# A change to a kernel

A Trainium2 kernel in raw Bass. Each change is traced through the code before it is run; then its result is given, and at the end why.

## The inputs

The reference program's inputs, by name, type and shape:

~~~text
L0_attn_x: float32 [8, 512, 128]
L0_attn_q_proj_weight: float32 [128, 128]
L0_attn_k_proj_weight: float32 [128, 128]
L0_attn_v_proj_weight: float32 [128, 128]
L0_attn_o_proj_weight: float32 [128, 128]
L0_ffn_router_w: float32 [64, 128]
L0_ffn_e_bias: float32 [64]
L0_ffn_Wg: float32 [64, 128, 64]
L0_ffn_Wu: float32 [64, 128, 64]
L0_ffn_Wd: float32 [64, 64, 128]
L0_ffn_SWg: float32 [128, 128]
L0_ffn_SWu: float32 [128, 128]
L0_ffn_SWd: float32 [128, 128]
~~~

## The kernel

This version passes the check below. Parts that the changes do not touch are left out, as marked.

~~~python
import math
from contextlib import ExitStack
import concourse.bass as bass
from concourse import mybir
F32 = mybir.dt.float32
F32R = mybir.dt.float32r
BF16 = mybir.dt.bfloat16
ALU = mybir.AluOpType
ACT = mybir.ActivationFunctionType
AX_X = mybir.AxisListType.X
P = 128
B, S, D = 8, 512, 128
NH, C = 16, 8
NT = S // P
E, I = 64, 64
PAIRS = E * I // P
SHARED = 0
UNITS = PAIRS + 1
NG = 8
GE = E // NG
TK_STEPS = 20
CONSTS = 5
TOPG = 4
ROUTE_SCALE = 2.5
EPS = 1e-5
HG = 4
GROUPS = NH // HG
RING = 8
STACK_PAIRS = NH // 2
RING_PAIRS = RING // 2
SPLIT_BY_DVE = 3
CHUNKS = 9
PARTS = 3
MAX_PARTS = 2
QK_ROWS = PARTS * PARTS * C
STACK = 96
VW = C + 1
VPAD = NH * VW + 32 - VW
BIG = 3.0e38
FOUND = 1.0e38
HEAD_COLS = 1280
KB_AT = (0, 512, 1024, 896)
ST_PARTS = ((0,), (1, 3), (2,))
MX_PARTS = ((0, 1), (2,), (3,))
HEAD = {'mx': (0.1, 0.43, 0.75), 'st': (0.15, 0.222, 0.7), 'mask': 0.82}
PACKED_HEAD = {'mx': (0.1, 0.28, 0.75), 'st': (0.179, 0.2, 0.6), 'mask': 0.92}
GROUP = {'mn': (-0.22, 0.14), 'mT': 0.42, 'pv': 0.05, 'ot': 0.67, 'on': 0.99}
PACKED_GROUP = {'mn': (-0.22, 0.19), 'mT': 0.42, 'pv': 0.1, 'ot': 0.57, 'on': 1.19}
TAIL = {'attT': 0.45, 'oproj': 1.1, 'ln': (1.25, 1.25, 1.35), 'x1': (2.05, 2.35, 2.65, 2.95), 'x1T': 3.5, 'router': 4.4, 'tk': 4.4, 'coefT': 0.6}
PACKED_TAIL = {'attT': 0.9, 'oproj': 1.437, 'ln': (1.7, 1.7, 1.8), 'x1': (2.641, 2.641, 2.641, 2.641), 'x1T': 3.553, 'router': 4.091, 'tk': 4.091, 'coefT': 0.8}
MOE_EVEN = {'u': 0.513, 'a': 0.25, 'b': 0.763, 'd': 2.813, 'h': 1.6}
MOE_ODD = {'u': 0.65, 'a': 0.15, 'b': 0.658, 'd': 2.95, 'h': 0.9, 'hi': 1.9, 'lo': 2.0}
FINISH = {'fin': 1.95, 'finT': 2.45, 'ln': (2.45, 2.5, 2.75), 'finx': (3.3, 3.6, 3.9, 4.2)}
def attention_places(max_at, st_at, pace, proj_at, stack_at, tail_at, tk_pace, head, group, tail):
    out = [(proj_at - 3.4, "ld", 0), (proj_at, "q", 0), (proj_at + 1, "k", 0), (proj_at + 2, "v", 0),
           (tail_at - 4, "ldtok", 0)]
    for step in range(2):
        out += [(proj_at + 0.5 + 0.4 * step, "qsplit", step), (proj_at + 1.5 + 0.4 * step, "ksplit", step)]
    for g in range(GROUPS):
        last = HG * (g + 1) * pace
        out += [(max_at + last + group["mT"] * pace, "mT", g)]
        out += [(st_at + last + group[kind] * pace, kind, g) for kind in ("pv", "ot", "on")]
        out += [(max_at + last + off * pace, "mn", MAX_PARTS * g + step) for step, off in enumerate(group["mn"])]
    for j in range(STACK_PAIRS):
        at = stack_at[j] if j < RING_PAIRS else st_at + 2 * (j - RING_PAIRS + 1) * pace + stack_at[RING_PAIRS]
        out.append((at, "rs", j))
    for h in range(NH):
        out += [(max_at + (h + off) * pace, "mx", 3 * h + part) for part, off in enumerate(head["mx"])]
        out += [(st_at + (h + off) * pace, "st", 3 * h + part) for part, off in enumerate(head["st"])]
        out.append((st_at + (h + head["mask"]) * pace, "mask", h))
    out += [(tail_at + tail[kind], kind, 0) for kind in ("attT", "oproj", "x1T", "router")]
    out += [(tail_at + at, "x1", t) for t, at in enumerate(tail["x1"])]
    out += [(tail_at + at, "ln", step) for step, at in enumerate(tail["ln"])]
    out += [(tail_at + tail["tk"] + tk_pace * step, "tk", step) for step in range(TK_STEPS)]
    coef_at = tail_at + tail["tk"] + tk_pace * TK_STEPS + tail["coefT"]
    out.append((coef_at, "coefT", 0))
    out += [(max(moe_place("h", UNITS + 2 * j - 3) - UNITS, coef_at) + 0.1, "c", j) for j in range(2)]
    return out
def moe_place(kind, u):
    return u + (MOE_ODD if u % 2 else MOE_EVEN)[kind]
STEADY_ARGS = (-55.75, -46.0, 2, -64.5, (-59.15, -52.9, -49.4, -47.4, 0.3), -10.25, 0.27)
PACKED_ARGS = ((5.5, 10.496, 1.05, -3.25, (2.6, 4.3, 7.839, 10.9, 0.55), 27.773, 0.094), (22.25, 27.5, 1.1, 13.708, (22.25, 24.5, 26.1, 28.35, 0.05), 56.25, 0.22))
STEADY = attention_places(*STEADY_ARGS, HEAD, GROUP, TAIL)
PACKED = {n: attention_places(*args, PACKED_HEAD, PACKED_GROUP, PACKED_TAIL) for n, args in enumerate(PACKED_ARGS)}
BEYOND = 3.558
WEIGHT_LOADS = (-5.881, -4.25, -0.25, 2.9, 5.15, 6.8, 8.95, 12.296, 15.45)
WEIGHT_SPLITS = (-0.861, 2.046, 5.9, 6.7, 9.03, 9.15, 9.249, 15.9, 15.949)
def split_down(u):
    return u % 2 == 1
def moe_places():
    out = []
    for u in range(UNITS):
        if split_down(u):
            out += [(moe_place("hi", u), "hi", u), (moe_place("lo", u), "lo", u)]
        out += [(u, "g", u)] + [(moe_place(kind, u), kind, u) for kind in ("u", "a", "b", "d")]
        if u != SHARED:
            out.append((moe_place("h", u), "h", u))
    for j in range(2, PAIRS // 2):
        out.append((moe_place("h", 2 * j - 2) + 0.05, "c", j))
    out += [(UNITS + FINISH[kind], kind, 0) for kind in ("fin", "finT")]
    out += [(UNITS + at, "finx", t) for t, at in enumerate(FINISH["finx"])]
    out += [(UNITS + at, "ln", 3 + step) for step, at in enumerate(FINISH["ln"])]
    return out
def order(first_step, last_step, batches):
    out = []
    for n in batches:
        for at, kind, i in STEADY:
            if first_step <= math.floor(n + max((at - BEYOND) / UNITS, -2)) <= last_step:
                out.append((n * UNITS + at, kind, n, i))
        if first_step <= n <= last_step:
            out += [(n * UNITS + at, kind, n, i) for at, kind, i in moe_places()]
    return [(kind, n, i) for _, kind, n, i in sorted(out, key=lambda x: x[0])]
def prologue_order():
    here = set(order(-2, -1, range(B)))
    out = [(at, kind, n, i) for n in PACKED for at, kind, i in PACKED[n] if (kind, n, i) in here]
    assert len(out) == len(here)
    out += [(at, "wld", 0, j) for j, at in enumerate(WEIGHT_LOADS)]
    out += [(at, "chunk", 0, j) for j, at in enumerate(WEIGHT_SPLITS)]
    return [(kind, n, i) for _, kind, n, i in sorted(out, key=lambda x: x[0])]
FILL = dict(mx=1, st=1, tk=1)
FILL_BEFORE, FILL_START = 8, 24
BANK_SM = ("q", "k", "v", "mx", "mT")
BANK_O = ("pv", "ot", "attT", "oproj", "x1T", "router", "coefT", "finT")
LN = ("oproj", "finT")
class Segment:
    def __init__(self, tasks):
        self.tasks = tasks
        self.numbers = {}
        for kinds in (BANK_SM, BANK_O, LN, ("q", "k")) + tuple((k,) for k in {t[0] for t in tasks}):
            here = [t for t in tasks if t[0] in kinds]
            self.numbers[kinds] = {t: n + 1 for n, t in enumerate(here)}
    def nth(self, kinds, task):
        return self.numbers.get(kinds, {}).get(task, 0)
    def last(self, kinds, task):
        here = [t for t in self.tasks[:self.tasks.index(task)] if t[0] in kinds]
        return here[-1] if here else None
    def total(self, kinds):
        return len(self.numbers.get(kinds, {}))
def build(nc, x, xT, wqT, wkT, wvT, woT, rwT, bias, Wg, Wu, Wd, SWgu, SWd, ident, causal, out):
    x_tok = x.rearrange("(b t p) d -> b p t d", t=NT, p=P)
    out_tok = out.rearrange("(b t p) d -> b p t d", t=NT, p=P)
    q_rows_dram = nc.dram_tensor("q_rows_dram", [2, PARTS, PARTS, C, NH, S], BF16).ap()
    k_rows_dram = nc.dram_tensor("k_rows_dram", [2, PARTS, PARTS, C, NH, S], BF16).ap()
    coef_dram = nc.dram_tensor("coef_dram", [2, E, S], F32).ap()
    ALL = Segment(prologue_order() + order(0, B - 1, range(B)))
    with ExitStack() as ctx:
        def sb(name, shape, dt=F32):
            return ctx.enter_context(nc.sbuf_tensor(name, shape, dt))
        def bank(name):
            return ctx.enter_context(nc.psum_tensor(name, [P, 512], F32))
        def sem(name):
            return ctx.enter_context(nc.semaphore(name))
# ... lines 153 to 176 left out
        probs = sb("probs", [P, HG, HEAD_COLS])
# ... lines 178 to 205 left out
        hid = sb("hid", [P, 3, S])
        hid_hi, hid_lo = sb("hid_hi", [P, S], F32R), sb("hid_lo", [P, S], F32R)
        coef_b = sb("coef_b", [P, 2, 2, S])
        out_sb = sb("out_sb", [P, NT, D])
        acc, pg, pu, ob = bank("acc"), bank("pg"), bank("pu"), bank("ob")
        sm_bank = bank("sm0"), bank("sm1")
        st_bank = bank("st0"), bank("st1")
# ... lines 213 to 215 left out
        ob_full, ob_free = sem("ob_full"), sem("ob_free")
# ... lines 217 to 220 left out
        maxparts_done = sem("maxparts_done")
        maxrows_in = [sem(f"maxrows_in{g}") for g in range(GROUPS)]
        st_full, exp_done = sem("st_full"), sem("exp_done")
        probs_ready = sem("probs_ready")
        var_done, rstd_done = sem("var_done"), sem("rstd_done")
        x1hi_done, coef_done = sem("x1hi_done"), sem("coef_done")
        coef_stored = sem("coef_stored")
        c_in = [sem(f"c_in{j}") for j in range(2)]
        g_full, u_full, d_full = sem("g_full"), sem("u_full"), sem("d_full")
        tanh_done, a_done, b_done = sem("tanh_done"), sem("a_done"), sem("b_done")
        h_done = sem("h_done")
        hidhi_done = sem("hidhi_done")
        low_done = sem("low_done")
        acc_free = sem("acc_free")
        out_ready, out_stored = sem("out_ready"), sem("out_stored")
        dve_step = sem("dve_step")
        wq_in, wkv_in = sem("wq_in"), sem("wkv_in")
        w_in = sem("w_in")
        id_in = sem("id_in")
        split_in = [sem(f"split_in{j}") for j in range(5)]
        hi_done = sem("hi_done")
        lo_done = sem("lo_done")
        waiting_free = sem("waiting_free")
        zero_done = sem("zero_done")
        filler_done = sem("filler_done")
        const_done = sem("const_done")
        wide, narrow = E * I // 2, E * I // 4
        waiting = probs[:, :, :].rearrange("p h c -> p (h c)")
        coef_flat = coef_b[:, :, :, :].rearrange("p a j t -> p (a j t)")
        chunks = [(SWgu, sgu_hi[:, :], sgu_lo[:, :], hid[:, 0, 0:2 * P], 0),
                  (Wg[:, 0:wide], wg_hi[:, 0:wide], wg_lo[:, 0:wide], waiting[:, 0:wide], 1),
                  (Wu[:, 0:wide], wu_hi[:, 0:wide], wu_lo[:, 0:wide], waiting[:, wide:2 * wide], 2)]
        for src, hi, lo, parts in ((Wg, wg_hi, wg_lo, (2, 3)), (Wu, wu_hi, wu_lo, (2, 3)), (Wd, wd_hi, wd_lo, (0, 1))):
            for part in parts:
                cols, half = slice(part * narrow, (part + 1) * narrow), part % 2
# ... lines 256 to 258 left out
        small = [(wo_sb, woT), (rw_sb, rwT), (bias_sb, bias.unsqueeze(0).to_broadcast([P, E])),
                 (sd_sb, SWd), (wd_sb, Wd[:, PAIRS // 2 * D:])]
        block = ctx.enter_context(nc.Block())
        def after(eng, seg, s, kinds, task, per=1):
            n = seg.nth(kinds, task)
            if n:
                eng.wait_ge(s, n * per)
        def bank_free(eng, seg, s, kinds, task, banks=1):
            n = seg.nth(kinds, task) - banks
            if n > 0:
                eng.wait_ge(s, n)
        def sm_of(seg, task):
            return sm_bank[seg.nth(BANK_SM, task) % 2]
        def for_dve(task):
            return task in (("lo", B - 1, UNITS - 2), ("h", B - 1, UNITS - 1))
        def group_nth(seg, kind, n, g):
            return sum(t[0] == kind and t[2] == g and t[1] <= n for t in seg.tasks)
        def ring_nth(seg, n, j):
            return sum(t[0] == "rs" and t[2] % RING_PAIRS == j % RING_PAIRS and (t[1], t[2]) <= (n, j)
                       for t in seg.tasks)
        @block.sync
        def _(sp):
            sp.dma_start(wq_sb[:, :], wqT).then_inc(wq_in, 16)
            def store_part(kind, par, p):
                dst = q_rows_dram[par, p] if kind == "q" else k_rows_dram[par, :, p]
                sp.dma_start(dst.rearrange("o c h t -> (c h) o t"),
                             qk_parts[:, kind == "k", p, :].unsqueeze(1).to_broadcast([P, PARTS, S]))\
                    .then_inc(parts_stored, 16)
            def tasks(seg):
                for kind, n, i in seg.tasks:
# ... lines 289 to 307 left out
                    if kind == "q" and n == 0:
                        sp.dma_start(id_sb[:, :], ident).then_inc(id_in, 16)
                        sp.dma_start(hid[:, 1, :], causal).then_inc(id_in, 16)
                    if kind == "rs" and (n, i) == (0, 1):
                        for dst, src in small:
# ... lines 313 to 326 left out
                    if kind == "rs":
                        after(sp, seg, parts_stored, ("q", "k"), ("k", n, 0), 16 * PARTS)
                        before = (n, i - RING_PAIRS) if i >= RING_PAIRS else (n - 1, i + STACK_PAIRS - RING_PAIRS)
                        after(sp, seg, st_full, ("st",), ("st", before[0], 3 * 2 * (before[1] + 1) - 1))
                        hs, j = slice(2 * i, 2 * i + 2), i % RING_PAIRS
                        for stack, dram in ((q_stack, q_rows_dram), (k_stack, k_rows_dram)):
                            sp.dma_start(stack[0:QK_ROWS, 2 * j:2 * j + 2, :],
                                         dram[par, :, :, :, hs].rearrange("a b c h t -> (a b c) h t"))\
                                .then_inc(stacked[j], 16)
                    if kind == "mT":
                        after(sp, seg, sm_free, BANK_SM, (kind, n, i))
                        dst = q_stack[QK_ROWS:QK_ROWS + MAX_PARTS, HG * i % RING:HG * i % RING + HG, :]
                        sp.dma_start(dst.rearrange("p h (t q) -> p (h t) q", q=P), max_rows[:, :])\
                            .then_inc(maxrows_in[i], 16)
                    if kind == "coefT":
                        after(sp, seg, ob_free, BANK_O, task)
                        sp.dma_start(coef_dram[par], coef_T[:, :]).then_inc(coef_stored, 16)
                    if kind == "c":
                        after(sp, seg, coef_stored, ("coefT",), ("coefT", n, 0), 16)
                        before = ("h", n, 2 * i - 2) if i >= 2 else ("h", n - 1, UNITS - 3 + 2 * i)
                        after(sp, seg, h_done, ("h",), before)
                        src = coef_dram[par, 4 * i:4 * i + 4].rearrange("(e j) t -> e (j t)", e=2)
                        sp.dma_start(coef_b[:, i % 2, :, :].rearrange("p j t -> p (j t)"),
                                     src.unsqueeze(0).to_broadcast([I, 2, 2 * S])).then_inc(c_in[i % 2], 16)
                    if kind == "finx" and i == NT - 1:
                        after(sp, seg, out_ready, ("finx",), (kind, n, i))
                        sp.dma_start(out_tok[n], out_sb[:, :, :]).then_inc(out_stored, 16)
            tasks(ALL)
            sp.wait_ge(out_stored, 16 * B)
        @block.tensor
        def _(pe):
# ... lines 358 to 360 left out
            def fill(many):
                for _ in range(many):
                    pe.matmul(acc[:, :], filler[:, 0:P], filler[:, :], start=True, stop=True)
            def split_products(psum, hi, lo, par):
                pe.matmul(psum[:, :], hi, x1_hi[:, par, :], start=True, stop=False)
                pe.matmul(psum[:, :], hi, x1_lo[:, par, :], start=False, stop=False)
                return pe.matmul(psum[:, :], lo, x1_hi[:, par, :], start=False, stop=True)
            def tasks(seg):
                before = None
                for kind, n, i in seg.tasks:
# ... lines 371 to 424 left out
                    if kind == "pv":
                        after(pe, seg, probs_ready, ("mask",), ("mask", n, HG * i + HG - 1))
                        after(pe, seg, sm_free, BANK_SM, ("v", n, 0))
                        for kb in range(NT):
                            wide = S - kb * P
                            for j in range(HG):
                                c0 = (HG * i + j) * VW
                                mm = pe.matmul(ob[32 * j:32 * j + 32, kb * P:S], v_sb[:, par, kb, c0:c0 + 32],
                                               probs[:, j, KB_AT[kb]:KB_AT[kb] + wide],
                                               start=(kb == 0), stop=(kb == NT - 1))
                        mm.then_inc(ob_full, 1)
                    if kind == "ot" or kind == "attT" or kind == "x1T" or kind == "finT":
                        if kind == "x1T":
# ... lines 438 to 440 left out
                        for t in range(NT):
                            src = {"ot": ev[:, t * P:(t + 1) * P], "attT": att[:, t, :],
                                   "x1T": x1[:, par, t, :], "finT": ev[:, t * P:(t + 1) * P]}[kind]
                            mm = pe.transpose(ob[:, t * P:(t + 1) * P], src, id_sb[:, :])
                        mm.then_inc(ob_full, 1)
                    if kind == "oproj" or kind == "router":
                        lhs, rhs, wide = (ev, wo_sb, D) if kind == "oproj" else (x1T, rw_sb, E)
                        for t in range(NT):
                            mm = pe.matmul(ob[:, t * wide:(t + 1) * wide], lhs[:, t * P:(t + 1) * P], rhs[:, :],
                                           start=True, stop=True)
                        mm.then_inc(ob_full, 1)
                    if kind == "coefT":
                        after(pe, seg, coef_done, ("coefT",), task)
                        for t in range(NT):
                            mm = pe.transpose(ob[0:E, t * P:(t + 1) * P], chosen[:, t, :], id_sb[:, :])
                        mm.then_inc(ob_full, 1)
                    if kind == "g":
                        bank_free(pe, seg, a_done, ("g",), task)
                        after(pe, seg, ob_free, BANK_O, ("x1T", n, 0))
                        w = slice((i - 1) * P, i * P)
                        hi, lo = (sgu_hi[:, 0:P], sgu_lo[:, 0:P]) if i == SHARED else (wg_hi[:, w], wg_lo[:, w])
                        split_products(pg, hi, lo, par).then_inc(g_full, 1)
                    if kind == "u":
                        bank_free(pe, seg, b_done, ("u",), task)
                        w = slice((i - 1) * P, i * P)
                        hi, lo = (sgu_hi[:, P:2 * P], sgu_lo[:, P:2 * P]) if i == SHARED else (wu_hi[:, w], wu_lo[:, w])
                        split_products(pu, hi, lo, par).then_inc(u_full, 1)
                    if kind == "d":
                        if i == SHARED:
                            after(pe, seg, acc_free, ("fin",), ("fin", n - 1, 0))
                        first, last = i == 0, i == UNITS - 1
                        if split_down(i):
                            w = slice(i // 2 * D, (i // 2 + 1) * D)
                            after(pe, seg, low_done, ("lo",), ("lo", n, i))
                            pe.matmul(acc[:, :], wd_hi[:, w], hid_hi[:, :], start=first, stop=False)
                            pe.matmul(acc[:, :], wd_hi[:, w], hid_lo[:, :], start=False, stop=False)
                            pe.matmul(acc[:, :], wd_lo[:, w], hid_hi[:, :], start=False, stop=last)\
                                .then_inc(d_full, 1)
                        else:
                            w = sd_sb[:, :] if i == SHARED else wd_sb[:, (i // 2 - 1) * D:i // 2 * D]
                            if i == SHARED:
                                after(pe, seg, b_done, ("b",), ("b", n, i))
                            else:
                                after(pe, seg, h_done, ("h",), ("h", n, i))
                            pe.matmul(acc[:, :], w, hid[:, i % 3, :], start=first, stop=last).then_inc(d_full, 1)
            pe.wait_ge(filler_done, 1)
            fill(FILL_BEFORE)
            tasks(ALL)
        @block.scalar
        def _(act):
            def tasks(seg):
                for kind, n, i in seg.tasks:
                    task = (kind, n, i)
                    par = n % 2
                    if kind == "chunk":
                        _, hi, _, place, at = chunks[i]
                        act.wait_ge(split_in[at], 16 * sum(c[4] == at for c in chunks[:i + 1]))
                        act.activation(hi, place, ACT.Copy).then_inc(hi_done, 1)
                    if kind in ("q", "k"):
                        after(act, seg, sm_full, BANK_SM, task)
                        after(act, seg, parts_stored, ("q", "k"), ("k", n - 1, 0), 16 * PARTS)
                        act.activation(qk_parts[:, kind == "k", 0, :], sm_of(seg, task)[:, :], ACT.Copy)\
                            .then_inc(part1_done, 1)
                    if kind == "st":
                        h, part = divmod(i, 3)
                        after(act, seg, st_full, ("st",), task)
                        if (n, i) == (0, 0):
                            act.wait_ge(waiting_free, SPLIT_BY_DVE)
                        if part == 0 and h % HG == 0:
                            before = ("pv", n, h // HG - 1) if h else ("pv", n - 1, GROUPS - 1)
                            after(act, seg, ob_full, BANK_O, before)
                        wide = sum(S - kb * P for kb in ST_PARTS[part])
                        at = KB_AT[ST_PARTS[part][0]]
                        act.activation(probs[:, h % HG, at:at + wide], st_bank[i % 2][:, 0:wide], ACT.Exp,
                                       scale=C ** -0.5).then_inc(exp_done, 1)
                    if kind in ("pv", "attT"):
                        after(act, seg, ob_full, BANK_O, task)
                        act.activation(ev[:, :], ob[:, :], ACT.Copy).then_inc(ob_free, 1)
                    if kind == "x1T":
                        after(act, seg, ob_full, BANK_O, task)
                        after(act, seg, coef_stored, ("coefT",), ("coefT", n - 1, 0), 16)
                        act.activation(x1T[:, :], ob[:, :], ACT.Copy)
                        after(act, seg, u_full, ("u",), ("u", n - 2, UNITS - 1))
                        act.activation(x1_hi[:, par, :], ob[:, :], ACT.Copy).then_inc(x1hi_done, 1)
                    if kind == "router":
                        after(act, seg, ob_full, BANK_O, task)
                        act.activation(th[:, :, :].rearrange("p t e -> p (t e)"), ob[:, 0:NT * E], ACT.Tanh,
                                       scale=0.5).then_inc(ob_free, 1)
                    if kind == "coefT":
                        after(act, seg, ob_full, BANK_O, task)
                        act.activation(coef_T[:, :], ob[0:E, :], ACT.Copy).then_inc(ob_free, 1)
                    if kind == "g":
                        after(act, seg, g_full, ("g",), task)
                        before = (n, i - 3) if i >= 3 else (n - 1, UNITS + i - 3)
                        if split_down(before[1]):
                            after(act, seg, low_done, ("lo",), ("lo", *before))
                        else:
                            after(act, seg, d_full, ("d",), ("d", *before))
                        act.activation(hid[:, i % 3, :], pg[:, :], ACT.Tanh, scale=0.5).then_inc(tanh_done, 1)
                    if kind == "hi":
                        after(act, seg, h_done, ("h",), ("h", n, i))
                        before = seg.last(("hi",), task)
                        if before:
                            after(act, seg, d_full, ("d",), ("d", *before[1:]))
                        act.activation(hid_hi[:, :], hid[:, i % 3, :], ACT.Copy).then_inc(hidhi_done, 1)
                    if kind == "fin":
                        after(act, seg, d_full, ("d",), ("d", n, UNITS - 1))
                        after(act, seg, ob_full, BANK_O, seg.last(("ot", "oproj", "finT"), task))
                        act.activation(ev[:, :], acc[:, :], ACT.Copy).then_inc(acc_free, 1)
            tasks(ALL)
        @block.gpsimd
        def _(pool):
            pool.memset(k_stack[64:STACK, :, :], 1.0).then_inc(zero_done, 1)
            pool.wait_ge(zero_done, 1)
            pool.memset(v_sb[:, :, :, :], 0.0).then_inc(zero_done, 1)
            def tasks(seg):
                for kind, n, i in seg.tasks:
                    task = (kind, n, i)
                    if kind == "chunk" and i >= SPLIT_BY_DVE:
                        _, hi, lo, place, _ = chunks[i]
                        pool.wait_ge(hi_done, i + 1)
                        pool.tensor_tensor(lo, place, hi.bitcast(F32), ALU.subtract).then_inc(lo_done, 1)
                    if kind == "mask":
                        after(pool, seg, exp_done, ("st",), ("st", n, 3 * i + 2))
                        blocks = probs[:, i % HG, :].rearrange("p (a b) -> p a b", b=P)
                        for diagonal in (blocks[:, 0:5:4, :], blocks[:, 7:9, :]):
                            ins = pool.affine_select(out=diagonal, in_=diagonal, compare_op=ALU.is_ge, fill=0.0,
                                                     base=0, pattern=[[0, 2], [1, P]], channel_multiplier=-1)
                        ins.then_inc(probs_ready, 1)
                    if kind == "ln" and i % 3 == 2:
                        after(pool, seg, var_done, LN, ("oproj" if i == 2 else "finT", n, 0))
                        pool.tensor_tensor(rstd[:, :], var_eps[:, :], half_power[:, :], ALU.pow)\
                            .then_inc(rstd_done, 1)
                    if kind == "h" and not for_dve(task):
                        after(pool, seg, b_done, ("b",), ("b", n, i))
                        half, j = divmod(i - 1, 2)
                        many = sum(t[0] == "c" and (t[1], t[2]) <= (n, half) and t[2] % 2 == half % 2
                                   for t in seg.tasks)
                        if many and seg.nth(("c",), ("c", n, half)):
                            pool.wait_ge(c_in[half % 2], 16 * many)
                        pool.tensor_tensor(hid[:, i % 3, :], hid[:, i % 3, :], coef_b[:, half % 2, j, :], ALU.mult)\
                            .then_inc(h_done, 1)
                    if kind == "lo" and not for_dve(task):
                        after(pool, seg, hidhi_done, ("hi",), ("hi", n, i))
                        pool.tensor_tensor(hid_lo[:, :], hid[:, i % 3, :], hid_hi[:, :].bitcast(F32),
                                           ALU.subtract).then_inc(low_done, 1)
            tasks(ALL)
        @block.vector
        def _(dve):
            steps = [0]
            last_of = {}
            def done(ins, chain):
                steps[0] += 1
                ins.then_inc(dve_step, 1)
                last_of[chain] = steps[0]
            def ready(chain):
                if chain in last_of:
                    dve.wait_ge(dve_step, last_of[chain])
# ... lines 599 to 604 left out
            def add_residual(seg, task, out, x_in):
                after(dve, seg, ob_full, BANK_O, task)
                return dve.tensor_tensor(out.rearrange("p t d -> p (t d)"), ob[:, :],
                                         x_in.rearrange("p t d -> p (t d)"), ALU.add)
            def norm_step(seg, i, task, src):
# ... lines 610 to 622 left out
                else:
                    ready("ln")
                    dve.tensor_scalar(var_eps[:, :], mv[:, :, 1], EPS, None, ALU.add).then_inc(var_done, 1)
            def normalise(seg, task, t, dst, src):
                if t == 0:
                    after(dve, seg, rstd_done, LN, task)
                return dve.tensor_scalar(dst[:, t, :], src[:, t, :], mv[:, t, 0:1], rstd[:, t:t + 1],
                                         ALU.subtract, ALU.mult)
            sfc_groups = sfc[:, :].rearrange("p (g e) -> p g e", e=GE)
            def of_pairs(out, ap, many, op):
                return dve.tensor_reduce(out, ap[:, 0:many].rearrange("p (g e) -> p g e", e=2), AX_X, op)
            def merge(many, hi, lo, hi_out):
                m = many // 2
                of_pairs(both[:, 0:m, 0], lo, many, ALU.max)
                of_pairs(both[:, 0:m, 1], hi, many, ALU.min)
                return of_pairs(hi_out, hi, many, ALU.max)
            def merge_rest(many, lo_out):
                return dve.tensor_reduce(lo_out, both[:, 0:many // 2, :], AX_X, ALU.max)
            firsts, seconds = (top_two[:, :, :, e].rearrange("p t g -> p (t g)") for e in range(2))
            def each_tile(f):
                for t in range(NT):
                    last = f(t)
                return last
            def routing_step(i):
                last = None
                if i == 0:
                    last = dve.tensor_scalar(th[:, :, :], th[:, :, :], 0.5, 0.5, ALU.mult, ALU.add)
                elif i == 1:
                    last = dve.tensor_tensor(sfc[:, :].rearrange("p (t e) -> p t e", t=NT), th[:, :, :],
                                             bias_sb[:, :].unsqueeze(1).to_broadcast([P, NT, E]), ALU.add)
                elif i == 2:
                    of_pairs(pair_hi[:, :], sfc, NT * E, ALU.max)
                    last = of_pairs(pair_lo[:, :], sfc, NT * E, ALU.min)
                elif i == 3:
                    last = merge(NT * E // 2, pair_hi, pair_lo, quad_a[:, :])
                elif i == 4:
                    last = merge_rest(NT * E // 2, quad_b[:, :])
                elif i == 5:
                    last = merge(NT * E // 4, quad_a, quad_b, firsts)
                elif i == 6:
                    last = merge_rest(NT * E // 4, seconds)
                elif i == 7:
                    last = dve.tensor_reduce(gs[:, :, 0:NG], top_two[:, :, :, :], AX_X, ALU.add)
                elif i == 8:
                    last = each_tile(lambda t: dve.max(g_top[:, t, :], gs[:, t, 0:NG]))
                elif i == 9:
                    last = dve.tensor_reduce(g_keep[:, :, 0:TOPG], g_top[:, :, 0:TOPG].unsqueeze(3), AX_X, ALU.max)
                elif i == 10:
                    last = each_tile(lambda t: dve.match_replace(g_found[:, t, :], g_keep[:, t, :], gs[:, t, :], BIG))
                elif i == 11:
                    last = dve.tensor_scalar(g_mask[:, :, :], g_found[:, :, 0:NG], FOUND, None, ALU.is_ge)
                elif i == 12:
                    last = dve.tensor_tensor(sfc_groups, sfc_groups, g_mask[:, :, :].rearrange("p t g -> p (t g)")
                                             .unsqueeze(2).to_broadcast([P, NT * NG, GE]), ALU.mult)
                elif i == 13:
                    last = each_tile(lambda t: dve.max(e_top[:, t, :], sfc[:, t * E:(t + 1) * E]))
                elif i == 14:
                    last = each_tile(lambda t: dve.match_replace(chosen[:, t, :], e_top[:, t, :],
                                                                 sfc[:, t * E:(t + 1) * E], BIG))
                elif i == 15:
                    last = dve.scalar_tensor_tensor(chosen[:, :, :], chosen[:, :, :], FOUND, th[:, :, :],
                                                    ALU.is_ge, ALU.mult)
                elif i == 16:
                    last = dve.reduce_sum(w_sum[:, :], chosen[:, :, :], AX_X)
                elif i == 17:
                    last = dve.tensor_scalar(w_sum[:, :], w_sum[:, :], 1e-20, None, ALU.add)
                elif i == 18:
                    last = dve.reciprocal(w_sum[:, :], w_sum[:, :])
                else:
                    dve.scalar_tensor_tensor(chosen[:, :, :], chosen[:, :, :], 0.5 * ROUTE_SCALE,
                                             w_sum[:, :].unsqueeze(2).to_broadcast([P, NT, E]),
                                             ALU.mult, ALU.mult).then_inc(coef_done, 1)
                    return
                done(last, "tk")
            def tasks(seg):
                steps[0] = 0
                last_of.clear()
                for kind, n, i in seg.tasks:
                    task = (kind, n, i)
                    par = n % 2
                    if kind == "chunk" and i < SPLIT_BY_DVE:
                        _, hi, lo, place, _ = chunks[i]
                        dve.wait_ge(hi_done, i + 1)
                        dve.tensor_tensor(lo, place, hi.bitcast(F32), ALU.subtract).then_inc(waiting_free, 1)
                    if kind in ("q", "k"):
                        after(dve, seg, part1_done, ("q", "k"), task)
                        bank_free(dve, seg, parts_done, ("q", "k"), task)
                        dve.tensor_tensor(rest[:, :], sm_of(seg, task)[:, :], qk_parts[:, kind == "k", 0, :],
                                          ALU.subtract).then_inc(sm_free, 1)
                    if kind in ("qsplit", "ksplit"):
                        parts = qk_parts[:, kind == "ksplit"]
# ... lines 714 to 720 left out
                    if kind == "v" and n == 0:
                        dve.wait_ge(id_in, 32)
                        dve.tensor_copy(id_bf[:, :], id_sb[:, :]).then_inc(const_done, 1)
                        dve.tensor_copy(causal_sb[:, :], hid[:, 1, :]).then_inc(const_done, 1)
                        dve.wait_ge(zero_done, 2)
                        for half in range(2):
# ... lines 727 to 748 left out
                    if kind == "mn":
# ... lines 750 to 754 left out
                        else:
                            ready("mn")
                            dve.scalar_tensor_tensor(max_parts[:, 1, :], rm, -1.0, max_parts[:, 0, :],
                                                     ALU.mult, ALU.subtract).then_inc(maxparts_done, 1)
                    if kind == "mT":
                        after(dve, seg, sm_full, BANK_SM, task)
                        before = ("mT", n, i - 1) if i else ("mT", n - 1, GROUPS - 1)
                        if seg.nth(("mT",), before):
                            dve.wait_ge(maxrows_in[before[2]], 16 * group_nth(seg, *before))
                        dve.tensor_copy(max_rows[:, :], sm_of(seg, task)[0:MAX_PARTS * HG * NT, 0:P // 2].bitcast(BF16))\
                            .then_inc(sm_free, 1)
# ... lines 766 to 769 left out
                    if kind == "on":
# ... lines 771 to 773 left out
                        dve.tensor_tensor(dst, o[:, :, :, 0:C], rden[:, :, :].unsqueeze(3)
                                          .to_broadcast([P, NT, HG, C]), ALU.mult).then_inc(ob_free, 1)
                    if kind == "oproj":
                        after(dve, seg, xtok_in, ("ldtok",), ("ldtok", n, 0), 16)
# ... lines 778 to 784 left out
                    if kind == "x1T":
                        after(dve, seg, x1hi_done, ("x1T",), task)
                        dve.tensor_tensor(x1_lo[:, par, :], ob[:, :], x1_hi[:, par, :].bitcast(F32),
                                          ALU.subtract).then_inc(ob_free, 1)
                    if kind == "tk":
                        if i == 0:
                            after(dve, seg, ob_free, BANK_O, ("router", n, 0))
                        else:
                            ready("tk")
                        routing_step(i)
                    if kind == "a":
                        after(dve, seg, tanh_done, ("g",), ("g", n, i))
                        dve.scalar_tensor_tensor(hid[:, i % 3, :], hid[:, i % 3, :], 1.0, pg[:, :],
                                                 ALU.add, ALU.mult).then_inc(a_done, 1)
                    if kind == "b":
                        after(dve, seg, a_done, ("a",), ("a", n, i))
                        after(dve, seg, u_full, ("u",), ("u", n, i))
                        if i == SHARED:
                            ins = dve.scalar_tensor_tensor(hid[:, i % 3, :], hid[:, i % 3, :], 0.5, pu[:, :],
                                                           ALU.mult, ALU.mult)
                        else:
                            ins = dve.tensor_tensor(hid[:, i % 3, :], hid[:, i % 3, :], pu[:, :], ALU.mult)
                        ins.then_inc(b_done, 1)
                    if kind == "h" and for_dve(task):
                        after(dve, seg, b_done, ("b",), ("b", n, i))
                        half, j = divmod(i - 1, 2)
                        many = sum(t[0] == "c" and (t[1], t[2]) <= (n, half) and t[2] % 2 == half % 2
                                   for t in seg.tasks)
                        if many and seg.nth(("c",), ("c", n, half)):
                            dve.wait_ge(c_in[half % 2], 16 * many)
                        dve.tensor_tensor(hid[:, i % 3, :], hid[:, i % 3, :], coef_b[:, half % 2, j, :], ALU.mult)\
                            .then_inc(h_done, 1)
                    if kind == "lo" and for_dve(task):
                        after(dve, seg, hidhi_done, ("hi",), ("hi", n, i))
                        dve.tensor_tensor(hid_lo[:, :], hid[:, i % 3, :], hid_hi[:, :].bitcast(F32),
                                           ALU.subtract).then_inc(low_done, 1)
                    if kind == "finT":
                        add_residual(seg, task, y[:, :, :], x1[:, par]).then_inc(ob_free, 1)
                    if kind == "finx":
                        if i == 0 and n > 0:
                            dve.wait_ge(out_stored, 16 * n)
                        normalise(seg, ("finT", n, 0), i, out_sb, y).then_inc(out_ready, 1)
            tasks(ALL)
def kernel(**inputs):
    import numpy as np
    import concourse.bacc as bacc
    from concourse.bass_utils import run_bass_kernel_spmd
    a = {k.removeprefix("L0_attn_").removeprefix("L0_ffn_"): np.asarray(v) for k, v in inputs.items()}
    quads = {k: a[k].reshape(E // 4, 2, 2, *a[k].shape[1:]) for k in ("Wg", "Wu", "Wd")}
    arrays = {
        "x": a["x"].reshape(B * S, D),
# ... lines 836 to 848 left out
    aps = {k: nc.dram_tensor(f"in_{k}", v.shape, mybir.dt.from_np(v.dtype), kind="ExternalInput").ap()
           for k, v in arrays.items()}
    out = nc.dram_tensor("out_0", (B * S, D), F32, kind="ExternalOutput").ap()
# ... lines 852 to 855 left out
~~~

## The check

Each version is built for the chip and then run in the instruction-level simulator with its race detector on. The run must end, and the outputs must be finite and agree with the reference within bounds. A version can fail by a data race, a semaphore race, a deadlock, NaN or inf, wrong values, a read of memory that it has not written, or a refusal by the build. The simulator fills memory that was never written with NaN and refuses most reads of bytes that still belong to an earlier tile. The race detector takes semaphore waits and drains, with what follows from them, as order. Queue order serves between TensorE's matmuls and transposes, except in the row-tile case below; on another engine it does not order a compute instruction's write after an earlier compute instruction's read, whatever the distance. It also counts as data races, when nothing orders them, two engines on one PSUM bank and 32-partition quadrant, reads included; two matmuls from different row tiles of one tiling mode into one bank and quadrant; and two Pool instructions in which different Q7 cores both read or both write the same 16 partitions, the cores being counted from each operand's start partition. A wait on an engine's compute instruction covers its earlier compute instructions. Most reads of SBUF or PSUM bytes last written under another tensor's name are refused, padding included.

## Change 1, to the kernel above

~~~diff
--- before.py
+++ after.py
@@ -76,8 +76,11 @@
     out.append((coef_at, "coefT", 0))
     out += [(max(moe_place("h", UNITS + 2 * j - 3) - UNITS, coef_at) + 0.1, "c", j) for j in range(2)]
     return out
-def moe_place(kind, u):
-    return u + (MOE_ODD if u % 2 else MOE_EVEN)[kind]
+LAST = {'u': 0.5, 'a': 0.25, 'b': 0.763, 'd': 2.813, 'h': 0.9}
+LAST_FINISH = 1.0
+def moe_place(kind, u, n=0):
+    places = (LAST, LAST) if n == B - 1 else (MOE_EVEN, MOE_ODD)
+    return u + places[u % 2][kind]
 STEADY_ARGS = (-55.75, -46.0, 2, -64.5, (-59.15, -52.9, -49.4, -47.4, 0.3), -10.25, 0.27)
 PACKED_ARGS = ((5.5, 10.496, 1.05, -3.25, (2.6, 4.3, 7.839, 10.9, 0.55), 27.773, 0.094), (22.25, 27.5, 1.1, 13.708, (22.25, 24.5, 26.1, 28.35, 0.05), 56.25, 0.22))
 STEADY = attention_places(*STEADY_ARGS, HEAD, GROUP, TAIL)
@@ -85,21 +88,22 @@
 BEYOND = 3.558
 WEIGHT_LOADS = (-5.881, -4.25, -0.25, 2.9, 5.15, 6.8, 8.95, 12.296, 15.45)
 WEIGHT_SPLITS = (-0.861, 2.046, 5.9, 6.7, 9.03, 9.15, 9.249, 15.9, 15.949)
-def split_down(u):
-    return u % 2 == 1
-def moe_places():
+def split_down(n, u):
+    return u % 2 == 1 and n < B - 1
+def moe_places(n):
     out = []
     for u in range(UNITS):
-        if split_down(u):
-            out += [(moe_place("hi", u), "hi", u), (moe_place("lo", u), "lo", u)]
-        out += [(u, "g", u)] + [(moe_place(kind, u), kind, u) for kind in ("u", "a", "b", "d")]
+        if split_down(n, u):
+            out += [(moe_place("hi", u, n), "hi", u), (moe_place("lo", u, n), "lo", u)]
+        out += [(u, "g", u)] + [(moe_place(kind, u, n), kind, u) for kind in ("u", "a", "b", "d")]
         if u != SHARED:
-            out.append((moe_place("h", u), "h", u))
+            out.append((moe_place("h", u, n), "h", u))
     for j in range(2, PAIRS // 2):
-        out.append((moe_place("h", 2 * j - 2) + 0.05, "c", j))
-    out += [(UNITS + FINISH[kind], kind, 0) for kind in ("fin", "finT")]
-    out += [(UNITS + at, "finx", t) for t, at in enumerate(FINISH["finx"])]
-    out += [(UNITS + at, "ln", 3 + step) for step, at in enumerate(FINISH["ln"])]
+        out.append((moe_place("h", 2 * j - 2, n) + 0.05, "c", j))
+    done = UNITS + (LAST_FINISH if n == B - 1 else 0)
+    out += [(done + FINISH[kind], kind, 0) for kind in ("fin", "finT")]
+    out += [(done + at, "finx", t) for t, at in enumerate(FINISH["finx"])]
+    out += [(done + at, "ln", 3 + step) for step, at in enumerate(FINISH["ln"])]
     return out
 def order(first_step, last_step, batches):
     out = []
@@ -108,7 +112,7 @@
             if first_step <= math.floor(n + max((at - BEYOND) / UNITS, -2)) <= last_step:
                 out.append((n * UNITS + at, kind, n, i))
         if first_step <= n <= last_step:
-            out += [(n * UNITS + at, kind, n, i) for at, kind, i in moe_places()]
+            out += [(n * UNITS + at, kind, n, i) for at, kind, i in moe_places(n)]
     return [(kind, n, i) for _, kind, n, i in sorted(out, key=lambda x: x[0])]
 def prologue_order():
     here = set(order(-2, -1, range(B)))
@@ -236,6 +240,7 @@
         dve_step = sem("dve_step")
         wq_in, wkv_in = sem("wq_in"), sem("wkv_in")
         w_in = sem("w_in")
+        wd_in = sem("wd_in")
         id_in = sem("id_in")
         split_in = [sem(f"split_in{j}") for j in range(5)]
         hi_done = sem("hi_done")
@@ -270,7 +275,22 @@
         def sm_of(seg, task):
             return sm_bank[seg.nth(BANK_SM, task) % 2]
         def for_dve(task):
-            return task in (("lo", B - 1, UNITS - 2), ("h", B - 1, UNITS - 1))
+            return task == ("h", B - 1, UNITS - 1)
+        def gate_bank(n, u):
+            return st_bank[0] if n == B - 1 and u % 2 else pg
+        def up_bank(n, u):
+            return st_bank[1] if n == B - 1 and u % 2 else pu
+        def one_before(n, u):
+            return (n, u - 2) if n == B - 1 and u >= 2 else (n, u - 1) if u and n < B - 1 else (n - 1, UNITS - 1)
+        probs_flat = probs[:, :, :].rearrange("p h c -> p (h c)")
+        wd_again = probs_flat[:, 0:PAIRS // 2 * D]
+        spare = [probs_flat[:, PAIRS // 2 * D + j * S:PAIRS // 2 * D + (j + 1) * S] for j in range(3)]
+        def hid_of(n, u):
+            return spare[u % 6 - 3] if n == B - 1 and u % 6 >= 3 else hid[:, u % 3, :]
+        def hid_before(n, u):
+            if n == B - 1 and u >= 3:
+                return (n, u - 6) if u >= 6 else None
+            return (n, u - 3) if u >= 3 else (n - 1, UNITS + u - 3)
         def group_nth(seg, kind, n, g):
             return sum(t[0] == kind and t[2] == g and t[1] <= n for t in seg.tasks)
         def ring_nth(seg, n, j):
@@ -338,6 +358,9 @@
                         dst = q_stack[QK_ROWS:QK_ROWS + MAX_PARTS, HG * i % RING:HG * i % RING + HG, :]
                         sp.dma_start(dst.rearrange("p h (t q) -> p (h t) q", q=P), max_rows[:, :])\
                             .then_inc(maxrows_in[i], 16)
+                    if kind == "attT" and n == B - 1:
+                        after(sp, seg, ob_full, BANK_O, ("pv", n, GROUPS - 1))
+                        sp.dma_start(wd_again, Wd[:, 0:PAIRS // 2 * D]).then_inc(wd_in, 16)
                     if kind == "coefT":
                         after(sp, seg, ob_free, BANK_O, task)
                         sp.dma_start(coef_dram[par], coef_T[:, :]).then_inc(coef_stored, 16)
@@ -455,21 +478,21 @@
                             mm = pe.transpose(ob[0:E, t * P:(t + 1) * P], chosen[:, t, :], id_sb[:, :])
                         mm.then_inc(ob_full, 1)
                     if kind == "g":
-                        bank_free(pe, seg, a_done, ("g",), task)
+                        after(pe, seg, a_done, ("a",), ("a", *one_before(n, i)))
                         after(pe, seg, ob_free, BANK_O, ("x1T", n, 0))
                         w = slice((i - 1) * P, i * P)
                         hi, lo = (sgu_hi[:, 0:P], sgu_lo[:, 0:P]) if i == SHARED else (wg_hi[:, w], wg_lo[:, w])
-                        split_products(pg, hi, lo, par).then_inc(g_full, 1)
+                        split_products(gate_bank(n, i), hi, lo, par).then_inc(g_full, 1)
                     if kind == "u":
-                        bank_free(pe, seg, b_done, ("u",), task)
+                        after(pe, seg, b_done, ("b",), ("b", *one_before(n, i)))
                         w = slice((i - 1) * P, i * P)
                         hi, lo = (sgu_hi[:, P:2 * P], sgu_lo[:, P:2 * P]) if i == SHARED else (wu_hi[:, w], wu_lo[:, w])
-                        split_products(pu, hi, lo, par).then_inc(u_full, 1)
+                        split_products(up_bank(n, i), hi, lo, par).then_inc(u_full, 1)
                     if kind == "d":
                         if i == SHARED:
                             after(pe, seg, acc_free, ("fin",), ("fin", n - 1, 0))
                         first, last = i == 0, i == UNITS - 1
-                        if split_down(i):
+                        if split_down(n, i):
                             w = slice(i // 2 * D, (i // 2 + 1) * D)
                             after(pe, seg, low_done, ("lo",), ("lo", n, i))
                             pe.matmul(acc[:, :], wd_hi[:, w], hid_hi[:, :], start=first, stop=False)
@@ -478,11 +501,14 @@
                                 .then_inc(d_full, 1)
                         else:
                             w = sd_sb[:, :] if i == SHARED else wd_sb[:, (i // 2 - 1) * D:i // 2 * D]
+                            if i % 2:
+                                w = wd_again[:, i // 2 * D:(i // 2 + 1) * D]
+                                pe.wait_ge(wd_in, 16)
                             if i == SHARED:
                                 after(pe, seg, b_done, ("b",), ("b", n, i))
                             else:
                                 after(pe, seg, h_done, ("h",), ("h", n, i))
-                            pe.matmul(acc[:, :], w, hid[:, i % 3, :], start=first, stop=last).then_inc(d_full, 1)
+                            pe.matmul(acc[:, :], w, hid_of(n, i), start=first, stop=last).then_inc(d_full, 1)
             pe.wait_ge(filler_done, 1)
             fill(FILL_BEFORE)
             tasks(ALL)
@@ -531,12 +557,12 @@
                         act.activation(coef_T[:, :], ob[0:E, :], ACT.Copy).then_inc(ob_free, 1)
                     if kind == "g":
                         after(act, seg, g_full, ("g",), task)
-                        before = (n, i - 3) if i >= 3 else (n - 1, UNITS + i - 3)
-                        if split_down(before[1]):
+                        before = hid_before(n, i)
+                        if before and split_down(*before):
                             after(act, seg, low_done, ("lo",), ("lo", *before))
-                        else:
+                        elif before:
                             after(act, seg, d_full, ("d",), ("d", *before))
-                        act.activation(hid[:, i % 3, :], pg[:, :], ACT.Tanh, scale=0.5).then_inc(tanh_done, 1)
+                        act.activation(hid_of(n, i), gate_bank(n, i)[:, :], ACT.Tanh, scale=0.5).then_inc(tanh_done, 1)
                     if kind == "hi":
                         after(act, seg, h_done, ("h",), ("h", n, i))
                         before = seg.last(("hi",), task)
@@ -578,9 +604,9 @@
                                    for t in seg.tasks)
                         if many and seg.nth(("c",), ("c", n, half)):
                             pool.wait_ge(c_in[half % 2], 16 * many)
-                        pool.tensor_tensor(hid[:, i % 3, :], hid[:, i % 3, :], coef_b[:, half % 2, j, :], ALU.mult)\
+                        pool.tensor_tensor(hid_of(n, i), hid_of(n, i), coef_b[:, half % 2, j, :], ALU.mult)\
                             .then_inc(h_done, 1)
-                    if kind == "lo" and not for_dve(task):
+                    if kind == "lo":
                         after(pool, seg, hidhi_done, ("hi",), ("hi", n, i))
                         pool.tensor_tensor(hid_lo[:, :], hid[:, i % 3, :], hid_hi[:, :].bitcast(F32),
                                            ALU.subtract).then_inc(low_done, 1)
@@ -794,16 +820,16 @@
                         routing_step(i)
                     if kind == "a":
                         after(dve, seg, tanh_done, ("g",), ("g", n, i))
-                        dve.scalar_tensor_tensor(hid[:, i % 3, :], hid[:, i % 3, :], 1.0, pg[:, :],
+                        dve.scalar_tensor_tensor(hid_of(n, i), hid_of(n, i), 1.0, gate_bank(n, i)[:, :],
                                                  ALU.add, ALU.mult).then_inc(a_done, 1)
                     if kind == "b":
                         after(dve, seg, a_done, ("a",), ("a", n, i))
                         after(dve, seg, u_full, ("u",), ("u", n, i))
                         if i == SHARED:
-                            ins = dve.scalar_tensor_tensor(hid[:, i % 3, :], hid[:, i % 3, :], 0.5, pu[:, :],
+                            ins = dve.scalar_tensor_tensor(hid_of(n, i), hid_of(n, i), 0.5, up_bank(n, i)[:, :],
                                                            ALU.mult, ALU.mult)
                         else:
-                            ins = dve.tensor_tensor(hid[:, i % 3, :], hid[:, i % 3, :], pu[:, :], ALU.mult)
+                            ins = dve.tensor_tensor(hid_of(n, i), hid_of(n, i), up_bank(n, i)[:, :], ALU.mult)
                         ins.then_inc(b_done, 1)
                     if kind == "h" and for_dve(task):
                         after(dve, seg, b_done, ("b",), ("b", n, i))
@@ -812,12 +838,8 @@
                                    for t in seg.tasks)
                         if many and seg.nth(("c",), ("c", n, half)):
                             dve.wait_ge(c_in[half % 2], 16 * many)
-                        dve.tensor_tensor(hid[:, i % 3, :], hid[:, i % 3, :], coef_b[:, half % 2, j, :], ALU.mult)\
+                        dve.tensor_tensor(hid_of(n, i), hid_of(n, i), coef_b[:, half % 2, j, :], ALU.mult)\
                             .then_inc(h_done, 1)
-                    if kind == "lo" and for_dve(task):
-                        after(dve, seg, hidhi_done, ("hi",), ("hi", n, i))
-                        dve.tensor_tensor(hid_lo[:, :], hid[:, i % 3, :], hid_hi[:, :].bitcast(F32),
-                                           ALU.subtract).then_inc(low_done, 1)
                     if kind == "finT":
                         add_residual(seg, task, y[:, :, :], x1[:, par]).then_inc(ob_free, 1)
                     if kind == "finx":
~~~

### Trace

1. The hunks, in order.
 - Places: `LAST` gives batch 7 its own `u`, `a`, `b`, `d`, `h` offsets. `LAST_FINISH` moves its finish by 1.0.
 - `split_down(n, u)`: batch 7 has no `hi`/`lo` tasks. `moe_places(n)` and `order` follow.
 - New semaphore `wd_in`.
 - `for_dve` keeps only `("h", 7, 32)`. New helpers are `gate_bank`, `up_bank`, `one_before`, `wd_again`, `spare`, `hid_of` and `hid_before`.
 - SP: a DMA of `Wd[:, 0:2048]` into `wd_again`, inside `probs`.
 - PE: `g`, `u` and `d` use the new banks, operands and waits.
 - ACT: `g` waits through `hid_before` and writes `hid_of`.
 - Pool: `h` on `hid_of`; every `lo` is on Pool.
 - DVE: `a`, `b`, `h` on the new places; the `lo` branch is removed.

2. Space in `probs`. HG * HEAD_COLS = 4 * 1280 = 5120 columns. `wd_again` takes 0..2047. The spares take 2048..2559, 2560..3071 and 3072..3583. There is no overlap and no new allocation.

3. Who still uses `probs` when the DMA starts? SP does `after(sp, seg, ob_full, BANK_O, ("pv", n, GROUPS - 1))`. That `pv` waited `probs_ready` for `("mask", 7, 15)`, and the mask waited `exp_done` for `("st", 7, 47)`. The exps, masks and PE reads are therefore ordered before the DMA. The spares are first written by ACT at g(7,3), after ACT's own `pv` task `after(act, seg, ob_full, BANK_O, task)` for (7, 3). No attention batch follows 7. This closes. The DMA's bytes do not overlap the spares.

4. Weights read by `d`. For odd i in batch 7, `w = wd_again[:, i // 2 * D:(i // 2 + 1) * D]`: i=1 takes 0..127, i=15 takes 896..1023, i=31 takes 1920..2047. The split chunks hold `Wd` parts 0 and 1 with narrow = 1024, the same 2048 columns at the same index. `pe.wait_ge(wd_in, 16)` waits for the full increment of one DMA. Both matmul operands are F32, as in the even-unit path.
 At i=1 the line `wd_sb[:, (i // 2 - 1) * D:i // 2 * D]` first evaluates `wd_sb[:, -128:0]` and then discards it. Whether the builder accepts an empty slice is not shown, so no verdict rests on it.

5. PSUM banks. For (7,1), `gate_bank` is `st_bank[0]` and `up_bank` is `st_bank[1]`. The last exps read them at st(7,46) and st(7,47). PE's pv(7,3) wait on the mask brings in `exp_done`, so PE's writes follow those reads. `one_before(7,0)` = (6,32) guards `pg`; `one_before(7,2)` = (7,0) guards `pg`; (7,3) gives (7,1) and guards st_bank[0]; (7,32) gives (7,30). a(7,1) waits `tanh_done`, so `a_done` covers both readers of the gate bank, and `b_done` covers the up bank. For n < 7, (n, u-1) gives the old count. The banks close.

6. `hid` reuse. For u=0,1,2 of batch 7, `hid_before` gives (6,30), (6,31), (6,32). The second is split and waits `low_done`; the others wait `d_full`. u=3,4,5 write fresh spare columns. u=6 uses hid[0] and waits d(7,0), placed at 2.813. u=9 uses spare[0] and waits d(7,3), placed at 5.813 against g at 9. u=31 uses hid[:, 1] (31 % 6 = 1) and waits d(7,25); u=32 uses hid[:, 2] and waits d(7,26). No cycle appears.

7. Increments of `low_done`. All are now made by Pool in task order; the last one is (6,31). The former mixture with DVE is gone.

8. Increments of `h_done`. There are 32 `h` tasks per batch, 256 in all. Pool makes numbers 1..255. DVE makes ("h", 7, 32), since `for_dve` returns `task == ("h", B - 1, UNITS - 1)`. PE waits 254 for d(7,30), 255 for d(7,31) and 256 for d(7,32). Question: is DVE's increment ordered after Pool's h(7,31)?
 In the old code DVE ran `lo` (7,31) at 31 + 2.0 = 33.0, before h(7,32) at 33.6. It waited `hidhi_done`, whose ACT instruction had waited `h_done` for (7,31). The removed block carried exactly that chain.

9. The waits left in front of DVE's h(7,32), now at 32.9. The first is `after(dve, seg, b_done, ("b",), ("b", n, i))`, DVE's own b(7,32). The second is `dve.wait_ge(c_in[half % 2], 16 * many)`, where half = 15.
 - c(7,15) sits at 28.95 and SP waited h(7,28) for it.
 - b(7,32) waited u_full(7,32). PE issues that `u` at 32.5, after d(7,29) at 31.813 and before d(7,30) at 32.813. PE has therefore waited only for h(7,29).
 - a(7,32) waited tanh(7,32), and ACT waited d(7,26) for its slot. PE's g(7,32) waited a(7,30) and its u waited b(7,30), both DVE.
 - `coefT` and `x1T` of batch 7 lie earlier in the list. `fin` comes after d(7,32).
 None of these reaches Pool's h(7,30) or h(7,31).

10. The consequence by counts. With Pool done through h(7,30), `h_done` = 254. If DVE finishes h(7,32), it becomes 255. PE's wait for 255 then passes and d(7,31) reads hid[:, 1] while Pool may still be multiplying it. With Pool at 253, the same increment would release d(7,30) too. The Trainium skill, in its overview of the engines, says they run in parallel and synchronise only through semaphores, so Pool and DVE have no implied order. The skill's GPSIMD page also gives about 4497 ns against 2293 ns for a 2048-element two-input add, so Pool is the slower side. The wait for 255 can be met by either of two increments that nothing orders. The same gap would leave hid[:, 1] unordered between Pool and PE as a derived data race.

11. Remaining places. `fin` at 35.95 follows d(7,32) at 34.813 and waits `d_full` on it. `d_full` is made by PE alone: d(6,32) at 34.813 precedes d(7,0) at 35.813 on the common scale. c(7,j) reuses its slot after h(7,2j-2), the last reader. `hi` runs only for n ≤ 6 with hid[:, i % 3], which matches `hid_of` there.

12. Weighing. The moved storage, banks and weights close by the waits quoted. The empty slice at i=1 is an open builder question. The firm fault is `h_done`: two engines increment it, and the chain that ordered the last increment went away with the DVE `lo`. The missing order exists on every schedule, whichever increment lands first, and the ambiguous wait precedes the unordered read. The forecast is a semaphore race on `h_done` at d(7,30) or d(7,31).

Verdict before the run: it fails with a semaphore race (chance of passing: 8 in 100).

### Result

The version failed with a semaphore race.

~~~text
SemaphoreRace: DVE (I-14518) increments semaphore 134:h_done from 255 to 256 and is not ordered after PE (I-7432)'s wait for it >= 254, which can be met by Pool (I-11020) (incremented it to 254) and also by this update: on hardware the wait may pass after either.
~~~

## Trying a fix

Steps 8 to 10 found it. PE's wait for 254 is d(7,30)'s. Pool (I-11020) supplies 254, and DVE (I-14518) makes `h_done` go from 255 to 256 at h(7,32), unordered. DVE must first wait for Pool's h(7,31), number 255; that wait also keeps the last `h` on DVE.

~~~diff
--- before.py
+++ after.py
@@ -833,4 +833,5 @@
                         ins.then_inc(b_done, 1)
                     if kind == "h" and for_dve(task):
+                        after(dve, seg, h_done, ("h",), ("h", n, i - 1))
                         after(dve, seg, b_done, ("b",), ("b", n, i))
                         half, j = divmod(i - 1, 2)
~~~

DVE's increment now follows all 255 Pool increments, including those that PE counts for 254 and 255, so neither wait can be met by it instead. No deadlock follows: Pool's h(7,31) needs b(7,31) and c(7,15), and DVE has issued b(7,31) earlier. The remaining risk is a second fault in the reused `probs` or PSUM banks; the quoted waits appear to close those. Chance of passing: 90 in 100.

The patched version passed the check.

The pass confirms that the added wait closes the race on `h_done`; the patched version was not run on a chip. It cures the fault and keeps the last `h` on DVE. It gives up any overlap of that `h` with Pool's h(7,31); the data of the two do not need that order. "DVE must first wait" is too strong: a semaphore of its own for that `h`, awaited by d(7,32), would also serve.

## Why change 1 failed

The deciding rule is that an uncounted increment by which the wait can also be met must be ordered after the wait, or after the increments that the wait counted. It comes from the check; the missing chain comes from the code. Before the change, DVE's `lo` (7,31) stood before its h(7,32) and supplied that order through `hidhi_done`. On a chip the result could be wrong (not run): PE could read hid[:, 0] or hid[:, 1] before Pool has multiplied it.

The trace in hindsight. The forecast of a semaphore race on `h_done` was right. Steps 8 to 10 decided it and hold. The run reported the first of the two places that step 12 allowed; the wait of d(7,31) was open by the same reasoning, though not reported.

Step 4's doubt about `wd_sb[:, -128:0]` is settled for the builder: the patched version keeps that line and passes. The storage, bank and `probs` reuse of steps 2 to 6 also stand unchanged in it. The data race that step 10 adds would follow from the early wait; it was not reported, and the patched version removes its cause.

To carry over. When a change removes an instruction from an engine that shares a counting semaphore with another engine, list the waits that went with it. Check that the engine's own increment is still ordered after the other engine's earlier increments, or after every wait they are meant to satisfy.
